# A change to a kernel

A Trainium2 kernel in raw Bass. Each change is traced through the code before it is run; then its result is given, and at the end why.

## The inputs

From the reference program:

~~~python
kernel_name = 'mk_gps_d1_gnn_r8_327e21'
~~~

The reference program's inputs, by name, type and shape:

~~~text
x: float32 [6250, 256]
src: int32 [100000]
dst: int32 [100000]
edge_type_3: int32 [100000]
node_type_4: int32 [6250]
L0_gnn_W_Q: float32 [3, 4, 8, 32, 32]
L0_gnn_W_K: float32 [3, 4, 8, 32, 32]
L0_gnn_W_V: float32 [3, 4, 8, 32, 32]
L0_gnn_W_E: float32 [3, 3, 8, 32, 32]
L0_gnn_mu: float32 [3, 8, 3]
L0_gnn_Wo: float32 [3, 256, 256]
L0_gnn_bo: float32 [3, 256]
L0_gnn_ln1_g: float32 [3, 256]
L0_gnn_ln1_b: float32 [3, 256]
L0_gnn_ln2_g: float32 [3, 256]
L0_gnn_ln2_b: float32 [3, 256]
L0_gnn_w1: float32 [3, 256, 1024]
L0_gnn_b1: float32 [3, 1024]
L0_gnn_w2: float32 [3, 1024, 256]
L0_gnn_b2: float32 [3, 256]
L0_gnn_out_g: float32 [256]
L0_gnn_out_b: float32 [256]
L0_mix_wq: float32 [256, 256]
L0_mix_wk: float32 [256, 256]
L0_mix_wv: float32 [256, 256]
L0_mix_wo: float32 [256, 256]
L0_mix_bo: float32 [256]
L0_mix_ln_k_g: float32 [64]
L0_mix_ln_k_b: float32 [64]
L0_mix_ln_v_g: float32 [64]
L0_mix_ln_v_b: float32 [64]
L0_ffn_Wr: float32 [256, 8]
L0_ffn_br: float32 [8]
L0_ffn_W1: float32 [8, 256, 256]
L0_ffn_b1: float32 [8, 256]
L0_ffn_g1: float32 [8, 256]
L0_ffn_be1: float32 [8, 256]
L0_ffn_m1: float32 [8, 256]
L0_ffn_v1: float32 [8, 256]
L0_ffn_W2: float32 [8, 256, 256]
L0_ffn_b2: float32 [8, 256]
L0_ffn_g2: float32 [8, 256]
L0_ffn_be2: float32 [8, 256]
L0_ffn_m2: float32 [8, 256]
L0_ffn_v2: float32 [8, 256]
L0_ffn_Wo: float32 [8, 256, 256]
L0_ffn_bo: float32 [8, 256]
~~~

## The kernel

This version passes the check below. Parts that the changes do not touch are left out, as marked.

~~~python
from contextlib import ExitStack, contextmanager
import numpy as np
import concourse.bass as bass
from concourse import mybir
ALU = mybir.AluOpType
ACT = mybir.ActivationFunctionType
F32 = mybir.dt.float32
BF16 = mybir.dt.bfloat16
I32 = mybir.dt.int32
AX = mybir.AxisListType.X
P = 128
N, E, D = 6250, 100000, 256
L, H, HD, TN, TE = 3, 8, 32, 4, 3
FF = 4 * D
NX, HE = 8, 256
MH, MD = 4, 64
CH = 512
NCH = -(-N // CH)
NB = CH // P
NP = NCH * CH
BLK = -(-N // P)
TILES = 784
EP = TILES * P
V = TILES + BLK - 1
VP = 104
VJ = V // VP
SC = 16
VK = V // SC
RW = D + H
# ... lines 30 to 37 stand in the diff
    return bass.ds(start, size)
@contextmanager
def stage(nc, name, names, pool_dmas=False):
    with ExitStack() as ctx:
        s = {n: ctx.enter_context(nc.semaphore(f"{name}_{n}")) for n in names.split()}
        with nc.Block() as block:
            yield block, s
        with nc.Block() as clear:
            if pool_dmas:
                @clear.gpsimd
                def _(pool):
                    pool.dma_reset()
                    for x in s.values():
                        pool.sem_clear(x)
            else:
                @clear.sync
                def _(sp):
                    for x in s.values():
                        sp.sem_clear(x)
class Arena:
    def __init__(self, tensor, words):
        self.tensor, self.words, self.at = tensor, words, 0
    def take(self, shape, dtype=F32, parts=P):
# ... lines 61 to 63 left out
        ap = self.tensor[0:parts, self.at:self.at + words]
        self.at += words
        assert self.at <= self.words, (self.at, self.words)
# ... lines 67 to 76 left out
def along(ap, axis, count):
    ap = ap.unsqueeze(axis)
# ... lines 79 to 81 left out
def build_constants(nc, k):
    with stage(nc, "const", "filled made ident") as (block, s):
# ... lines 84 to 106 left out
def build_visits(nc, k, src, dst, edge_type, node_type, dram):
# ... lines 108 to 120 left out
    with stage(nc, "tiles", "edges comb_last made comb_made reach stored_comb stored_reach types shifted typed") as (block, s):
        @block.sync
        def _(sp):
            for to, of in ((src_t, src), (dst_t, dst), (et_t, edge_type)):
                sp.dma_start(to[0:T, :], of.rearrange("(p f) -> p f", p=T)).then_inc(s["edges"], 16)
# ... lines 126 to 141 left out
        def _(dve):
            dve.wait_ge(s["edges"], 48)
# ... lines 144 to 153 left out
            dve.tensor_tensor(reach[0:T], blk_f[0:T], tile_no[0:T], ALU.add).then_inc(s["reach"], 1)
# ... lines 155 to 159 left out
    with stage(nc, "visits", "reach below count index got rel m1 m2 stored tile off turned copied last", True) as (block, s):
        @block.sync
        def _(sp):
# ... lines 163 to 167 left out
            for end in (0, 1 + V * P):
                sp.dma_start(dram.key[end:end + 1].unsqueeze(0), k.minus_col[1:2, 0:1]).then_inc(s["stored"], 16)
            with nc.allow_non_contiguous_dma(reason="once, a word per visit"):
                sp.dma_start(dram.blocks_i.rearrange("(j p) -> p j", p=VP), block_i[0:VP]).then_inc(s["stored"], 16)
# ... lines 172 to 174 left out
        def _(dve):
            dve.wait_ge(s["reach"], 16)
            for j in range(VJ):
# ... lines 178 to 182 left out
                dve.tensor_reduce(tile_of[0:VP, j:j + 1], below[0:VP], AX, ALU.add).then_inc(s["count"], 1)
            dve.wait_ge(s["count"], VJ)
            dve.tensor_copy(tile_idx[0:VP], tile_of[0:VP]).then_inc(s["index"], 1)
            dve.tensor_tensor(block_of[0:VP], visit_no[0:VP], tile_of[0:VP], ALU.subtract).then_inc(s["tile"], 1)
            dve.wait_ge(s["tile"], 1)
            dve.tensor_copy(block_i[0:VP], block_of[0:VP])
            dve.tensor_scalar(block_off[0:VP], block_of[0:VP], -float(P), None, ALU.mult).then_inc(s["off"], 1)
# ... lines 190 to 192 left out
            dve.tensor_tensor(keyrel[0:VP], dst_v, along(block_off[0:VP], 2, P), ALU.add).then_inc(s["rel"], 1)
# ... lines 194 to 197 left out
            dve.tensor_tensor(key[0:VP], dst_v, over[0:VP], ALU.add).then_inc(s["m2"], 1)
# ... lines 199 to 201 left out
            dve.tensor_tensor(key[0:VP], key[0:VP], over[0:VP], ALU.add).then_inc(s["last"], 1)
            for n, to in enumerate((k.idx_key, k.keycol)):
                for half in range(2):
                    dve.wait_ge(s["turned"], 2 * n + half + 1)
                    dve.tensor_copy(to[:, half * 4 * VP:(half + 1) * 4 * VP],
# ... lines 207 to 215 left out
        def _(pe):
            pe.wait_ge(s["got"], 16 * VJ)
            pe.wait_ge(s["rel"], 1)
            for n in range(2):
                for half in range(2):
                    for q in range(4):
                        j = half * 4 + q
                        of = got[0:VP, j, 0:P] if n == 0 else keyrel[0:VP, j, :]
                        t = pe.transpose(k.psum[:, 2 * n + half, q * VP:(q + 1) * VP], of, k.ident[0:VP, 0:VP])
                    t.then_inc(s["turned"], 1)
    a = Arena(k.arena, k.words)
    blocks_all = a.take([V])
    key_run = a.take([VK, P + 2])
# ... lines 229 to 239 stand in the diff
                             ).then_inc(s["keys"], 16)
# ... lines 241 to 246 stand in the diff
            by_quad = blocks_all[0:1, :].rearrange("p (n q) -> p n q", q=4)
# ... lines 248 to 258 stand in the diff
            dve.tensor_scalar(k.breaks[:, :, :], differ, -BIG, None, ALU.mult).then_inc(s["pen"], 1)
            dve.wait_ge(s["pen"], 1)
            for n in range(2):
                dve.tensor_reduce(edge[n], k.breaks[:, :, n:n + P], AX, ALU.min).then_inc(s["edges"], 1)
            for n in range(2):
                for half in range(2):
                    dve.wait_ge(s["turned"], 2 * n + half + 1)
                    dve.tensor_copy(k.edges[0:H, n].rearrange("p w v -> p v w")[:, half * H:(half + 1) * H],
                                    k.psum[0:H, 2 * n + half, 0:H * VK].rearrange("p (v w) -> p v w", v=H))
            dve.wait_ge(s["first"], 1)
            dve.tensor_copy(k.first_key[0:H, :], k.psum[0:H, 4, 0:VK])
        @block.tensor
        def _(pe):
            for n in range(2):
                pe.wait_ge(s["edges"], n + 1)
                for v in range(SC):
                    t = pe.matmul(k.psum[0:H, 2 * n + v // H, (v % H) * VK:(v % H + 1) * VK],
                                  k.ident[:, v * H:(v + 1) * H], edge[n], start=True, stop=True)
                    if v % H == H - 1:
                        t.then_inc(s["turned"], 1)
            pe.matmul(k.psum[0:H, 4, 0:VK], k.ones[0:1, 0:H], k.keycol[0:1, 0:V:SC], start=True, stop=True
                      ).then_inc(s["first"], 1)
# ... lines 281 to 291 left out
def norm_rows(dve, s, tag, n, x, out, moments, rstd, scale=None, shift=None):
    dve.wait_ge(s[f"{tag}_rstd"], n)
    for q in range(NB):
        ins = dve.tensor_scalar(out[:, q, :], x[:, q, :], moments[:, q, 0:1], rstd[:, q:q + 1],
                                ALU.subtract, ALU.mult)
    ins.then_inc(s[f"{tag}_unit"], 1)
    if scale is not None:
# ... lines 299 to 301 left out
        dve.tensor_tensor(out, out, along(shift, 1, NB), ALU.add).then_inc(s[f"{tag}_shifted"], 1)
# ... lines 303 to 305 left out
def inverse_root(pool, s, tag, n, moments, rstd, eps, minus_half):
    step = lambda name: s[f"{tag}_{name}"]
    pool.wait_ge(step("moments"), n)
    pool.tensor_tensor(rstd, moments[:, :, 1], eps, ALU.add).then_inc(step("eps"), 1)
# ... lines 310 to 323 left out
def build_input_norm(nc, k, x, dram):
    a = Arena(k.arena, k.words)
    rows = a.take([NP // P, D])
    unit, stats, moments, rstd = ([a.take(shape) for _ in range(2)] for shape in ([NB, D], [NB, 6], [NB, 2], [NB]))
    eps, minus_half = a.take([NB]), a.take([NB])
    with stage(nc, "innorm", "loaded stored0 stored1 consts passed " + norm_sems("ln")) as (block, s):
        s_stored = [s["stored0"], s["stored1"]]
        @block.sync
        def _(sp):
            sp.dma_start(rows, x.rearrange("(b p) d -> p b d", p=P)).then_inc(s["loaded"], 16)
# ... lines 334 to 341 left out
        def _(dve):
            def chunk(c):
                return rows[:, ds(c * NB, NB), :]
            def measure(c, b):
                norm_moments(dve, s, "ln", c + 1, chunk(c), stats[b], moments[b])
# ... lines 347 to 351 left out
            dve.wait_ge(s["loaded"], 16)
# ... lines 353 to 363 left out
def build_type_weights(nc, k, w, layer, weights):
# ... lines 365 to 370 left out
    with stage(nc, "typew", "loaded turned copied merged") as (block, s):
        @block.sync
        def _(sp):
            for t in range(TN):
                part = slice(t * HD, (t + 1) * HD)
                for of, to in ((w["W_Q"], weights[part, :, 0:HD]), (w["W_V"], weights[part, :, HD:2 * HD]),
                               (w["W_K"], wk[part])):
                    sp.dma_start(to, of[ds(layer, 1), t].rearrange("a h d e -> (a d) h e")).then_inc(s["loaded"], 16)
        @block.scalar
        def _(act):
            for e in range(TE):
                act.dma_start(we[:, :, e, :],
                              w["W_E"][ds(layer, 1), e].rearrange("a h d e -> (a d) h e")).then_inc(s["loaded"], 16)
            act.dma_start(mu, w["mu"][ds(layer, 1)].rearrange("a h t -> (a h t)").partition_broadcast(P)
                          ).then_inc(s["loaded"], 16)
        @block.tensor
        def _(pe):
            pe.wait_ge(s["loaded"], 16 * (3 * TN + TE + 1))
            for h in range(H):
                t = pe.transpose(k.psum[0:HD, h // 4, (h % 4) * P:(h % 4 + 1) * P], wk[:, h, :], k.ident[:, :])
            t.then_inc(s["turned"], 1)
# ... lines 392 to 397 left out
        def _(dve):
            dve.wait_ge(s["turned"], 1)
            dve.tensor_copy(wkT, k.psum[0:HD, 0:2, :].rearrange("p b (h n) -> p (b h) n", n=P)).then_inc(s["copied"], 1)
            dve.wait_ge(s["merged"], 1)
            dve.wait_ge(s["loaded"], 16 * (3 * TN + TE + 1))
# ... lines 403 to 407 left out
def build_rows(nc, k, weights, dram):
# ... lines 409 to 416 left out
    with stage(nc, "rows", names, True) as (block, s):
# ... lines 418 to 427 left out
        def _(sp):
            def step(n, b, i, one, two):
                sp.wait_ge(s["evac_lo"], n + 3)
                sp.wait_ge(s["evac_hi"], n + 3)
                rows = dram.rows[ds(n * P * TE, P * TE), :].rearrange("(p e) d -> p e d", e=TE)
                sp.dma_start(rows[:, :, 0:D], k_row[b].rearrange("p (e d) -> p e d", e=TE)).then_inc(s_k[b], 16)
                sp.dma_start(rows[:, :, D:KV], along(v_row[b], 1, TE)).then_inc(s_v[b], 16)
# ... lines 435 to 437 left out
            for b in range(2):
                sp.wait_ge(s_k[b], 16 * ((BLK + 1 - b) // 2))
                sp.wait_ge(s_v[b], 16 * ((BLK + 1 - b) // 2))
        @block.gpsimd
        def _(pool):
            def load(n, b):
                pool.dma_start(x[b], dram.state[ds(n * P, P), :]).then_inc(s_x[b], 16)
# ... lines 445 to 451 left out
            for b in range(2):
                pool.wait_ge(s_x[b], 16 * ((BLK + 1 - b) // 2))
        @block.vector
        def _(dve):
# ... lines 456 to 462 left out
            def step(n, b, i, one, two):
                if two:
                    dve.wait_ge(s["turned"], n + 1)
# ... lines 466 to 474 left out
        def _(act):
            def copy(n, b):
                act.wait_ge(s["turned"], n + 1)
                act.copy(placedT[b].rearrange("p h n -> p (h n)"),
                         k.psum[:, 0:2, :].rearrange("p a b -> p (a b)")).then_inc(s["copied"], 1)
            def step(n, b, i, one, two):
                if one:
                    act.wait_ge(s["multiplied"], n)
                    copy(n + 1, 1 - b)
# ... lines 484 to 486 left out
                move(act.copy, n, b, 0)
                move(act.copy, n, b, 2).then_inc(s["evac_lo"], 1)
            copy(0, 0)
            in_slots(act, BLK, step)
        @block.tensor
        def _(pe):
            def turn(n, b):
# ... lines 494 to 497 left out
                t.then_inc(s["turned"], 1)
            def step(n, b, i, one, two):
                pe.wait_ge(s["copied"], n + 1)
                if one:
# ... lines 502 to 509 left out
            in_slots(pe, BLK, step)
# ... lines 511 to 514 left out
def build_edges(nc, k, w, layer, dram):
    a = Arena(k.arena, k.words)
    ring = a.take([4 * RING, KV + H])
    cols = [a.take([4 * P], BF16) for _ in range(4)]
    away = [a.take([4 * P], BF16) for _ in range(2)]
    pick_t = [a.take([4, P]) for _ in range(2)]
    pick = [a.take([4, P]) for _ in range(2)]
    scores = [a.take([P]) for _ in range(2)]
    floor, both, ahead, most, less = a.take([P]), a.take([2 * P]), a.take([P]), a.take([P]), a.take([P])
    ends, heads, enter = a.take([2, SC]), a.take([2, SC]), a.take([2])
# ... lines 525 to 531 stand in the diff
    def keys(n):
# ... lines 533 to 541 stand in the diff
        " ".join([f"kv{j}" for j in range(RING)] + [f"cols{j}" for j in range(4)])
    with stage(nc, "edges", names, True) as (block, s):
        s_kv, s_cols = [s[f"kv{j}"] for j in range(RING)], [s[f"cols{j}"] for j in range(4)]
        @block.sync
        def _(sp):
            def load_cols(n):
                if n >= 4:
                    sp.wait_ge(s["pick_t"], n - 3)
                sp.dma_start(cols[n % 4], dram.keyrow[4 * n:4 * n + 4, :].rearrange("v s -> (v s)")
# ... lines 551 to 554 left out
            lay = ds(layer, 1)
            for n, to in vec.items():
                sp.dma_start(to, w[n][lay, :].rearrange("a d -> (a d)").partition_broadcast(P)).then_inc(s["weights_in"], 16)
# ... lines 558 to 562 left out
            for n in range(4, NQ):
# ... lines 564 to 566 left out
        def _(pool):
            for n in range(NQ):
                if n >= RING:
                    pool.wait_ge(s["summed"], 2 * (n - RING) + 2)
                for q in range(4):
                    m = 4 * n + q
                    pool.indirect_dma_start(
                        out=slots(n)[:, q, 0:KV], out_offset=None, in_=dram.rows,
                        in_offset=bass.IndirectOffsetOnAxis(ap=k.idx_key[:, m:m + 1], axis=0)
# ... lines 576 to 598 stand in the diff
                    act.activation(decay[0:H], gap[0:H], ACT.Exp, scale=-1.0).then_inc(s["decay"], 1)
                act.wait_ge(s["less"], c + 1)
                first = 4 * c % RING
                split = min(4, RING - first)
                for lo, hi in ((0, split), (split, 4)):
                    if lo < hi:
                        at = 4 * ((first + lo) % RING)
                        ins = act.activation(ring[:, at:at + 4 * (hi - lo), KV:KV + H],
                                             less[:, lo * 4 * H:hi * 4 * H].rearrange("p (v h) -> p v h", h=H),
# ... lines 608 to 623 stand in the diff
                for q in range(4):
# ... lines 625 to 651 stand in the diff
                if c:
                    pe.wait_ge(s["chained"], 2 * c)
                pe.matmul(k.psum[0:H, MISC, ends_at:ends_at + 2 * SC], k.sel[:, :], ends.rearrange("p a v -> p (a v)"),
                          start=True, stop=True).then_inc(s["chain_in"], 1)
            def to_visits(c):
                pe.wait_ge(s["chained"], 2 * c + 2)
                if c:
                    pe.wait_ge(s["masked"], c)
                pe.matmul(k.psum[:, MISC, heads_at:heads_at + SC], k.sel_back[0:H, :], k.forward[0:H, SC * c:SC * c + SC],
                          start=True, stop=True)
                pe.matmul(k.psum[:, MISC, heads_at + SC:heads_at + 2 * SC], k.sel_back[0:H, :],
                          backward[c % 2][0:H, 1:SC + 1], start=True, stop=True).then_inc(s["handed"], 1)
            def turn_most(c):
                pe.wait_ge(s["most"], c + 1)
                if c:
                    pe.wait_ge(s["less"], c)
                pe.transpose(k.psum[:, MISC, most_at:most_at + P], most, k.ident[:, :]).then_inc(s["most_t"], 1)
            def make_factor(c):
                pe.wait_ge(s["diag"], c)
                if c >= 2:
                    pe.wait_ge(s["rescaled"], c - 1)
                pe.matmul(k.psum[:, MISC, factor_at:factor_at + H], hot[0:H], diag[0:H], start=True, stop=False)
# ... lines 674 to 695 stand in the diff
                if n >= 2:
                    dve.wait_ge(s["summed"], 2 * (n - 2) + 2)
                dve.tensor_tensor(pick[n % 2], along(k.iota_row[:, :], 1, 4),
                                  along(k.keycol[:, 4 * n:4 * n + 4], 2, P), ALU.is_equal).then_inc(s["picked"], 1)
            def multiply(n):
                dve.wait_ge(s["expanded"], n + 1)
                dve.wait_ge(s_kv[n % RING], 64 * (n // RING + 1))
                b = 2 * (n % 2)
                dve.tensor_tensor(keys(n), k.psum[:, b:b + 2, :].rearrange("p b (q d) -> p (b q) d", d=D), keys(n),
                                  ALU.mult).then_inc(s["multiplied"], 1)
            def reduce(n):
                dve.wait_ge(s["multiplied"], n + 1)
                at = (n % 4) * 4 * H
                dve.tensor_reduce(scores[n // 4 % 2][:, at:at + 4 * H].rearrange("p (q h) -> p q h", h=H),
                                  keys(n).rearrange("p q (h d) -> p q h d", h=H), AX, ALU.add).then_inc(s["reduced"], 1)
            def weigh(p):
                n = p // 2
                if p % 8 == 0:
                    dve.wait_ge(s["weights"], n // 4 + 1)
                rows = pair_of(p)[:, :, D:KV].rearrange("p q (h d) -> p q h d", h=H)
                dve.tensor_tensor(rows, rows, along(pair_of(p)[:, :, KV:KV + H], 3, HD), ALU.mult).then_inc(s["weighed"], 1)
            def add(p, block):
                dve.wait_ge(s["summed"], p + 1)
                if p:
                    dve.wait_ge(s["carried"], p)
                    dve.wait_ge(s["added"], p)
                if p % 8 == 0 and p:
                    dve.wait_ge(s["rescaled"], p // 8)
                row = k.sums[:, ds(block, 1), :].rearrange("p a n -> p (a n)")
                dve.scalar_tensor_tensor(row, row, k.started[:, p:p + 1], k.psum[:, A_BANK + p % 2, 0:RW],
                                         ALU.mult, ALU.add).then_inc(s["added"], 1)
            def rescale(c, block):
                dve.wait_ge(s["factor"], c)
                dve.wait_ge(s["carried"], 8 * c)
                dve.wait_ge(s["added"], 8 * c)
                row = k.sums[:, ds(block, 1), 0:D].rearrange("p a (h d) -> p (a h) d", h=H)
                dve.tensor_tensor(row, row, along(k.psum[:, MISC, factor_at:factor_at + H], 2, HD), ALU.mult)
                row = k.sums[:, ds(block, 1), D:RW].rearrange("p a h -> p (a h)")
                dve.tensor_tensor(row, row, k.psum[:, MISC, factor_at:factor_at + H], ALU.mult).then_inc(s["rescaled"], 1)
            def put_floor(c):
                dve.wait_ge(s["turned"], c + 1)
                dve.tensor_scalar(floor, k.psum[:, MISC, turned_at:turned_at + P], -1.0e9, None,
                                  ALU.max).then_inc(s["floored"], 1)
            def scan_tiles(c):
                dve.wait_ge(s["floored"], c + 1)
                dve.tensor_tensor_scan(both[:, 0:P], k.breaks[:, c, 0:P], floor, -BIG,
                                       ALU.add, ALU.max).then_inc(s["scanned"], 1)
                dve.tensor_tensor_scan(both[:, P:2 * P][:, ::-1], k.breaks[:, c, 1:P + 1][:, ::-1], floor[:, ::-1], -BIG,
                                       ALU.add, ALU.max).then_inc(s["scanned"], 1)
# ... lines 745 to 750 left out
            def chain(c):
                dve.wait_ge(s["chain_in"], c + 1)
                if c:
                    dve.wait_ge(s["chained"], 2 * c)
                dve.tensor_tensor_scan(k.forward[0:H, SC * c + 1:SC * c + SC + 1], k.edges[0:H, 0, c, :],
                                       k.psum[0:H, MISC, ends_at:ends_at + SC], k.forward[0:H, SC * c:SC * c + 1],
                                       ALU.add, ALU.max).then_inc(s["chained"], 1)
                if c >= 2:
                    dve.wait_ge(s["handed"], c - 1)
                dve.tensor_tensor_scan(backward[c % 2][0:H, 0:SC][:, ::-1], k.edges[0:H, 1, c, :][:, ::-1],
                                       k.psum[0:H, MISC, ends_at + SC:ends_at + 2 * SC][:, ::-1], -BIG,
                                       ALU.add, ALU.max).then_inc(s["chained"], 1)
            def mask_heads(c):
                dve.wait_ge(s["handed"], c + 1)
                dve.tensor_tensor(heads, along(k.own[:, :], 1, 2),
                                  k.psum[:, MISC, heads_at:heads_at + 2 * SC].rearrange("p (a v) -> p a v", a=2),
                                  ALU.mult).then_inc(s["masked"], 1)
            def enter_visits(c):
                dve.wait_ge(s["masked"], c + 1)
                dve.tensor_reduce(enter, heads, AX, ALU.add).then_inc(s["entered"], 1)
            def scan_forward(c):
                dve.wait_ge(s["entered"], c + 1)
                dve.tensor_tensor_scan(ahead, k.breaks[:, c, 0:P], floor, enter[:, 0:1],
                                       ALU.add, ALU.max).then_inc(s["forward"], 1)
            def scan_backward(c):
# ... lines 776 to 778 left out
                dve.tensor_tensor_scan(most[:, ::-1], k.breaks[:, c, 1:P + 1][:, ::-1], ahead[:, ::-1], enter[:, 1:2],
                                       ALU.add, ALU.max).then_inc(s["most"], 1)
            def subtract(c):
                dve.wait_ge(s["most_t"], c + 1)
                if c:
                    dve.wait_ge(s["weights"], c)
                dve.tensor_tensor(less, k.psum[:, MISC, most_at:most_at + P], scores[c % 2],
                                  ALU.subtract).then_inc(s["less"], 1)
            def measure_gap(c):
# ... lines 788 to 790 left out
                dve.scalar_tensor_tensor(gap[0:H], most[0:H, 0:1], k.forward[0:H, SC * c:SC * c + 1], k.breaks[0:H, c, 0:1],
                                         ALU.subtract, ALU.subtract).then_inc(s["gap"], 1)
# ... lines 793 to 797 left out
                                  ALU.not_equal).then_inc(s["hot"], 1)
            def make_diag(c):
                dve.wait_ge(s["decay"], c)
                if c >= 2:
                    dve.wait_ge(s["factor"], c - 1)
                dve.wait_ge(s["hot"], 2 * c)
                dve.tensor_scalar(diag[0:H], k.ident[0:H, 0:H], decay[0:H, 0:1], None, ALU.mult).then_inc(s["diag"], 1)
            dve.memset(k.sums[:, 0:2, :], 0.0).then_inc(s["cleared"], 1)
            dve.memset(k.forward[0:H, 0:1], -BIG).then_inc(s["cleared"], 1)
# ... lines 807 to 855 stand in the diff
    pass
class Dram:
    pass
def setup(nc, ctx):
    k, dram = Kept(), Dram()
    def sb(name, shape, dtype=F32):
        return ctx.enter_context(nc.sbuf_tensor(name, shape, dtype))
    k.ident = sb("ident", [P, P])
    k.iota_row = sb("iota_row", [P, P])
    k.minus_col = sb("minus_col", [P, 1])
    k.ones = sb("ones", [P, H])
    k.zeros = sb("zeros", [P, RW], BF16)
    k.own = sb("own", [P, SC])
    k.sel = sb("sel", [P, H])
    k.sel_back = sb("sel_back", [H, P])
    k.first_key = sb("first_key", [H, VK])
# ... lines 872 to 878 stand in the diff
    k.forward = sb("forward", [H, V + 1])
    k.table = sb("table", [P, NCH * NB, RW])
    k.sums, k.queries = k.table[:, :, :], k.table[:, 2:, 0:D]
    k.tail_words = 6160
    k.tail = sb("tail", [P, k.tail_words])
    k.words = 24000
    k.arena = ctx.enter_context(nc.sbuf_tensor("arena", [P, k.words], F32))
    k.psum = ctx.enter_context(nc.psum_tensor("psum", [P, 8, 512], F32))
    def dr(name, shape, dtype=F32):
        return nc.dram_tensor(f"scratch_{name}", shape, dtype, kind="Internal").ap()
    dram.comb = dr("comb", (TILES, 2 * P))
    dram.reach = dr("reach", (TILES,))
    dram.keyrow = dr("keyrow", (V, P), BF16)
    dram.key = dr("key", (V * P + 2,))
    dram.blocks_i = dr("blocks_i", (V,), I32)
    dram.blocks_f = dr("blocks_f", (V,))
    dram.state = dr("state", (NP, D))
    dram.xn = dr("xn", (NP, D))
    dram.rows = dr("rows", (BLK * P * TE, KV))
    return k, dram
def transpose_chunk(pe, k, banks, rows, blocks=NB):
    for f in range(2):
        for q in range(blocks):
            t = pe.transpose(k.psum[:, banks + f, q * P:(q + 1) * P], rows[:, q, f * P:(f + 1) * P], k.ident[:, :])
    return t
def two_banks(k, bank):
    return k.psum[:, bank:bank + 2, :].rearrange("p a (b d) -> p (a b) d", d=D)
def copy_turned(act, k, bank, to):
    return act.copy(to.rearrange("p f n -> p (f n)"), k.psum[:, bank:bank + 2, :].rearrange("p a n -> p (a n)"))
def build_layer_tail(nc, k, dram):
    a = b = Arena(k.arena, k.words)
    sums = k.sums
# ... lines 911 to 920 left out
    with stage(nc, "tail", "consts state total inverse mean turned1 copied1 "
# ... lines 922 to 954 left out
        def _(dve):
            def average(c):
                rows = sums[:, ds(c * NB, NB), 0:D].rearrange("p q (h d) -> p q h d", h=H)
                dve.wait_ge(s["mean"], c)
                dve.tensor_scalar(total, sums[:, ds(c * NB, NB), D:RW], 1e-10, None, ALU.add).then_inc(s["total"], 1)
# ... lines 960 to 965 left out
            def first_norm(c):
                dve.wait_ge(s["attended"], c + 1)
                dve.wait_ge(s["state"], 16 * c + 16)
                dve.tensor_tensor(y, two_banks(k, 2), state, ALU.add).then_inc(s["added1"], 1)
                dve.wait_ge(s["added1"], c + 1)
                dve.tensor_tensor(y, y, along(vec["bo"], 1, NB), ALU.add).then_inc(s["biased1"], 1)
# ... lines 972 to 974 left out
            def residual(c):
                dve.wait_ge(s["ln1_shifted"], c + 1)
                dve.tensor_tensor(rest, unit, along(vec["b2"], 1, NB), ALU.add).then_inc(s["rest"], 1)
            def layers(c, one, two):
# ... lines 979 to 984 left out
                dve.tensor_tensor(y2, two_banks(k, 4), rest, ALU.add).then_inc(s["added2"], 1)
# ... lines 986 to 996 left out
        def _(pe):
# ... lines 998 to 1011 left out
            def first(c, j):
# ... lines 1013 to 1065 left out
def build_linear_attention(nc, k, w, mixed, experts, dram):
# ... lines 1067 to 1072 left out
    rows, rowsT = [a.take([D]) for _ in range(2)], a.take([2, P])
    kvs, square = [a.take([2 * MH, MD]) for _ in range(2)], a.take([2 * MH, MD])
    sums, mean, var, rstd = (a.take([2 * MH]) for _ in range(4))
    eps, minus_half, mask = a.take([2 * MH]), a.take([2 * MH]), a.take([BLK])
    zeros, paired, first = a.take([P]), a.take([2, P]), a.take([2, D])
    with stage(nc, "mixkv", "weights experts turned copied loaded0 loaded1 xturned xcopied projected summed mean centred squared "
# ... lines 1079 to 1081 left out
        def _(sp):
            for to, n in ((wq, "wq"), (wk, "wk"), (wv, "wv"), (wo, "wo")):
                sp.dma_start(to, w[n].rearrange("(f p) n -> p f n", p=P)).then_inc(s["weights"], 16)
            for to, n in zip(g, ("ln_k_g", "ln_k_b", "ln_v_g", "ln_v_b")):
                sp.dma_start(to, w[n].partition_broadcast(P)).then_inc(s["weights"], 16)
            def load(n, b):
                sp.dma_start(rows[b], dram.xn[ds(n * P, P), :]).then_inc(s_loaded[b], 16)
# ... lines 1089 to 1094 left out
            for to, n in zip(experts_at, ("W1", "W2", "Wo")):
                sp.dma_start(to, experts[n].rearrange("e (f p) n -> p (e f) n", p=P)).then_inc(s["experts"], 16)
# ... lines 1097 to 1099 left out
        def _(pool):
# ... lines 1101 to 1104 left out
            pool.affine_select(out=mask, in_=mask, compare_op=ALU.is_ge, fill=0.0, base=N - 1,
                               pattern=[[-P, BLK]], channel_multiplier=-1).then_inc(s["mask"], 1)
            with pool.Fori(0, BLK) as b:
                pool.wait_ge(s["var"], b + 1)
                pool.tensor_tensor(rstd, var, eps, ALU.add).then_inc(s["eps"], 1)
# ... lines 1110 to 1112 left out
        def _(pe):
# ... lines 1114 to 1119 left out
            t.then_inc(s["turned"], 1)
# ... lines 1121 to 1148 left out
        def _(act):
            act.wait_ge(s["turned"], 1)
# ... lines 1151 to 1153 left out
            act.copy(woT, k.psum[:, 2, :].rearrange("p (f n) -> p f n", f=2)).then_inc(s["copied"], 1)
            def copy(n):
                act.wait_ge(s["xturned"], n + 1)
                act.wait_ge(s["projected"], n)
                act.copy(rowsT.rearrange("p f n -> p (f n)"), k.psum[:, 3, 0:2 * P]).then_inc(s["xcopied"], 1)
# ... lines 1159 to 1172 left out
        def _(dve):
            dve.memset(zeros, 0.0).then_inc(s["zeroed"], 1)
# ... lines 1175 to 1178 left out
            def centre(n, b):
# ... lines 1180 to 1182 left out
                dve.tensor_reduce(sums, out, AX, ALU.add).then_inc(s["summed"], 1)
                dve.wait_ge(s["summed"], n + 1)
                dve.tensor_scalar(mean, sums, 1.0 / MD, None, ALU.mult).then_inc(s["mean"], 1)
# ... lines 1186 to 1188 left out
                dve.tensor_tensor(kvs[b], out, along(mean, 2, MD), ALU.subtract).then_inc(s["centred"], 1)
            def variance(n):
                dve.wait_ge(s["squared"], n + 1)
                dve.tensor_reduce(sums, square, AX, ALU.add).then_inc(s["spread"], 1)
                dve.wait_ge(s["spread"], n + 1)
                dve.tensor_scalar(var, sums, 1.0 / MD, None, ALU.mult).then_inc(s["var"], 1)
# ... lines 1195 to 1244 left out
def build_experts(nc, k, w, x, mixed, mix_bo, gnn_g, gnn_b, out_dram, dram):
# ... lines 1246 to 1298 left out
    with stage(nc, "experts", "x xn state turned copied mixed summed1 summed2 summed3 turned2 copied2 routed lbias most less exp "
# ... lines 1300 to 1328 left out
        def _(pe):
# ... lines 1330 to 1351 left out
            def first(c, e):
# ... lines 1353 to 1402 left out
        def _(act):
# ... lines 1404 to 1418 left out
            def first(c, e):
# ... lines 1420 to 1448 left out
        def _(dve):
# ... lines 1450 to 1469 left out
            def weigh(c):
                dve.wait_ge(s["routed"], c + 1)
                dve.tensor_tensor(logits, k.psum[:, 6, 0:NB * NX].rearrange("p (q e) -> p q e", q=NB),
                                  along(br, 1, NB), ALU.add).then_inc(s["lbias"], 1)
                dve.wait_ge(s["lbias"], c + 1)
                dve.tensor_reduce(most, logits, AX, ALU.max).then_inc(s["most"], 1)
                dve.wait_ge(s["most"], c + 1)
                dve.tensor_tensor(logits, logits, along(most, 2, NX), ALU.subtract).then_inc(s["less"], 1)
                dve.wait_ge(s["exp"], c + 1)
                dve.tensor_reduce(gsum, logits, AX, ALU.add).then_inc(s["gsum"], 1)
                dve.wait_ge(s["gsum"], c + 1)
                dve.reciprocal(ginv, gsum).then_inc(s["ginv"], 1)
# ... lines 1482 to 1509 left out
        k, dram = setup(nc, ctx)
# ... lines 1511 to 1530 left out
_PADDED = {"x": (NP, 0), "node_type_4": (NP, 0), "src": (EP, 0), "edge_type_3": (EP, 0), "dst": (EP, BLK * P - 1)}
def kernel(**inputs):
# ... lines 1533 to 1536 left out
    for name in _NAMES:
        a = np.ascontiguousarray(inputs[name])
        if name in _PADDED:
            rows, fill = _PADDED[name]
# ... lines 1541 to 1547 left out
~~~

## The check

Each version is built for the chip and then run in the instruction-level simulator with its race detector on. The run must end, and the outputs must be finite and agree with the reference within bounds. A version can fail by a data race, a semaphore race, a deadlock, NaN or inf, wrong values, a read of memory that it has not written, or a refusal by the build. The simulator fills memory that was never written with NaN and refuses most reads of bytes that still belong to an earlier tile.

## Change 1, to the kernel above

~~~diff
--- before.py
+++ after.py
@@ -30,8 +30,10 @@
 KV = 2 * D
 NQ = V // 4
 RING = 9
-LAG = 6
+LAG = 7
+ROWS = NQ + LAG + 1
 BIG = 1.0e30
+A_BANK, B_BANK, MISC = 4, 6, 7
 assert VJ * VP == V and SC * VK == V and NQ * 4 == V and SC == 16 and TILES % 112 == 0 and EP >= E
 TJ = TILES // 112
 def ds(start, size):
@@ -229,11 +231,12 @@
     differ = a.take([VK, P + 1], BF16)
     edge = [a.take([VK]) for _ in range(2)]
     step_f = a.take([NQ, 2])
-    with stage(nc, "runs", "blocks keys differ pen edges turned steps banks rows first loaded") as (block, s):
+    with stage(nc, "runs", "cleared blocks keys differ pen edges turned steps banks rows first loaded") as (block, s):
         @block.sync
         def _(sp):
             sp.dma_start(blocks_all, dram.blocks_f.partition_broadcast(P)).then_inc(s["blocks"], 16)
-            sp.dma_start(k.visit_row[0:1, :, 0:4], dram.blocks_i.rearrange("(n q) -> n q", q=4).unsqueeze(0)
+            sp.wait_ge(s["cleared"], 1)
+            sp.dma_start(k.visit_row[0:1, 0:NQ, 0:4], dram.blocks_i.rearrange("(n q) -> n q", q=4).unsqueeze(0)
                          ).then_inc(s["loaded"], 16)
             for v in range(SC):
                 sp.dma_start(key_run[v * H:(v + 1) * H], spread(dram.key, v * P, [0, H], [SC * P, VK], [1, P + 2])
@@ -241,6 +244,7 @@
             sp.wait_ge(s["loaded"], 16)
         @block.vector
         def _(dve):
+            dve.memset(k.visit_row[0:1, :, :], A_BANK).then_inc(s["cleared"], 1)
             dve.wait_ge(s["blocks"], 16)
             dve.memset(k.started[:, 0:1], 0.0)
             dve.tensor_tensor(k.started[:, 1:V // 2], blocks_all[:, 2:V:2], blocks_all[:, 1:V - 1:2], ALU.is_equal)
@@ -248,11 +252,12 @@
             dve.tensor_tensor(step_f[0:1], by_quad[:, :, 1:4:2], by_quad[:, :, 0:4:2], ALU.subtract).then_inc(s["steps"], 1)
             dve.wait_ge(s["steps"], 1)
             for pair in range(2):
-                dve.tensor_scalar(step_f[0:1, :, pair], step_f[0:1, :, pair], float(2 - pair), float(4 + pair),
+                dve.tensor_scalar(step_f[0:1, :, pair], step_f[0:1, :, pair], float(B_BANK - A_BANK - pair),
+                                  float(A_BANK + pair),
                                   ALU.mult, ALU.add).then_inc(s["banks"], 1)
             dve.wait_ge(s["banks"], 2)
             dve.wait_ge(s["loaded"], 16)
-            dve.tensor_copy(k.visit_row[0:1, :, 4:6], step_f[0:1])
+            dve.tensor_copy(k.visit_row[0:1, LAG + 1:, 4:6], step_f[0:1])
             dve.wait_ge(s["keys"], 16 * SC)
             dve.tensor_tensor(differ, key_run[:, :, 0:P + 1], key_run[:, :, 1:P + 2], ALU.not_equal).then_inc(s["differ"], 1)
             dve.wait_ge(s["differ"], 1)
@@ -525,7 +530,6 @@
     backward = [a.take([SC + 1]) for _ in range(2)]
     gap, decay, diag = a.take([1]), a.take([1]), a.take([H])
     hot, cold = a.take([P]), a.take([P])
-    A_BANK, B_BANK, MISC = 4, 6, 7
     turned_at, ends_at, heads_at, most_at, factor_at = 0, P, P + 32, P + 64, 2 * P + 64
     def slots(n):
         return ring[:, 4 * (n % RING):4 * (n % RING) + 4, :]
@@ -533,9 +537,10 @@
         return slots(n)[:, :, 0:D]
     def pair_of(p):
         return slots(p // 2)[:, 2 * (p % 2):2 * (p % 2) + 2, :]
-    def loaded(engine, n, places, low=0, high=BLK - 1):
+    def loaded(engine, n, places):
         return nc.values_load_multi_w_load_instructions(
-            k.visit_row[0:1, n, places], engines=(engine,), min_val=low, max_val=high)[1]
+            k.visit_row[0:1, n, places], engines=(engine,), min_val=0, max_val=BLK - 1,
+            skip_runtime_bounds_check_because="a visit's block is its number less its tile's, 0 to BLK - 1")[1]
     names = "away pick_t expanded multiplied reduced weighed picked summed added carried cleared weights_in " \
         "turned floored scanned spread chain_in chained handed masked entered forward most most_t less weights " \
         "gap decay hot diag factor rescaled " + \
@@ -576,23 +581,21 @@
                     ).then_inc(s_kv[n % RING], 16)
         @block.scalar
         def _(act):
-            def choose_t(n):
+            def measure(n):
                 act.wait_ge(s_cols[n % 4], 16 * (n // 4 + 1))
                 if n >= 2:
                     act.wait_ge(s["pick_t"], n - 1)
                 act.activation(away[n % 2], cols[n % 4], ACT.Abs, bias=k.minus_col[:, 0:1]).then_inc(s["away"], 1)
+            def choose_t(n):
                 act.wait_ge(s["away"], n + 1)
                 if n >= 2:
                     act.wait_ge(s["expanded"], n - 1)
                 act.activation(pick_t[n % 2].rearrange("p v s -> p (v s)"), away[n % 2], ACT.Relu,
                                bias=k.ones[:, 0:1], scale=-1.0).then_inc(s["pick_t"], 1)
-            def carry(n):
-                blocks = loaded(mybir.EngineType.Activation, n, slice(0, 4, 2))
-                for pair in range(2):
-                    p = 2 * n + pair
-                    act.wait_ge(s["summed"], p + 1)
-                    act.copy(k.sums[:, 1:, :][:, ds(blocks[pair], 1), :].rearrange("p a n -> p (a n)"),
-                             k.psum[:, B_BANK, 0:RW]).then_inc(s["carried"], 1)
+            def carry(p, block):
+                act.wait_ge(s["summed"], p + 1)
+                act.copy(k.sums[:, 1:, :][:, ds(block, 1), :].rearrange("p a n -> p (a n)"),
+                         k.psum[:, B_BANK, 0:RW]).then_inc(s["carried"], 1)
             def exponents(c):
                 if c:
                     act.wait_ge(s["gap"], c)
@@ -608,16 +611,22 @@
                                              ACT.Exp, scale=-1.0)
                 ins.then_inc(s["weights"], 1)
             for n in range(-2, NQ + LAG):
-                if n >= 6 and (n - 6) % 4 == 0 and (n - 6) // 4 < VK:
-                    exponents((n - 6) // 4)
+                old, c = n - LAG, (n - 6) // 4
+                if n + 2 < NQ:
+                    measure(n + 2)
+                if n >= 6 and (n - 6) % 4 == 0 and c < VK:
+                    exponents(c)
+                if old >= 0:
+                    carry(2 * old, blocks[0])
                 if n + 2 < NQ:
                     choose_t(n + 2)
-                if 0 <= n - LAG < NQ:
-                    carry(n - LAG)
+                if old >= 0:
+                    carry(2 * old + 1, blocks[1])
+                if 0 <= old + 1 < NQ:
+                    blocks = loaded(mybir.EngineType.Activation, old + 1, slice(0, 4, 2))
         @block.tensor
         def _(pe):
-            def expand(n):
-                blocks = loaded(mybir.EngineType.PE, n, slice(0, 4))
+            def expand(n, blocks):
                 pe.wait_ge(s["pick_t"], n + 1)
                 if n >= 2:
                     pe.wait_ge(s["multiplied"], n - 1)
@@ -625,27 +634,26 @@
                     t = pe.matmul(k.psum[:, 2 * (n % 2) + q // 2, (q % 2) * D:(q % 2 + 1) * D], pick_t[n % 2][:, q, :],
                                   k.queries[:, ds(blocks[q], 1), :].rearrange("p a d -> p (a d)"), start=True, stop=True)
                 t.then_inc(s["expanded"], 1)
-            def gather_up(n):
-                banks = loaded(mybir.EngineType.PE, n, slice(4, 6), A_BANK, B_BANK)
-                pe.wait_ge(s["picked"], n + 1)
-                for pair in range(2):
-                    p = 2 * n + pair
-                    pe.wait_ge(s["weighed"], p + 1)
-                    if p >= 2:
-                        pe.wait_ge(s["added"], p - 1)
-                    rows = pair_of(p)[:, :, D:KV + H]
-                    pe.matmul(k.psum[:, A_BANK + pair, 0:RW], pick[n % 2][:, 2 * pair, :],
-                              rows[:, 0], start=True, stop=True)
-                    if p:
-                        pe.wait_ge(s["carried"], p)
-                    pe.matmul(k.psum[:, B_BANK, 0:RW], k.zeros[0:1, 0:P], k.zeros[0:1, :], start=True, stop=True)
-                    pe.matmul(k.psum[:, ds(banks[pair], 1), 0:RW].rearrange("p a n -> p (a n)"),
-                              pick[n % 2][:, 2 * pair + 1, :], rows[:, 1],
-                              start=False, stop=True, skip_group_check=True).then_inc(s["summed"], 1)
+            def gather_up(p, bank):
+                n, pair = divmod(p, 2)
+                bank = nc.s_assert_within(bank, A_BANK, B_BANK, skip_runtime_bounds_check_because="written as one of "
+                                          "A_BANK, A_BANK + 1 and B_BANK")
+                if pair == 0:
+                    pe.wait_ge(s["picked"], n + 1)
+                pe.wait_ge(s["weighed"], p + 1)
+                if p >= 2:
+                    pe.wait_ge(s["added"], p - 1)
+                rows = slots(n)[:, 2 * pair:2 * pair + 2, D:KV + H]
+                pe.matmul(k.psum[:, A_BANK + pair, 0:RW], pick[n % 2][:, 2 * pair, :], rows[:, 0], start=True, stop=True)
+                if p:
+                    pe.wait_ge(s["carried"], p)
+                pe.matmul(k.psum[:, B_BANK, 0:RW], k.zeros[0:1, 0:P], k.zeros[0:1, :], start=True, stop=True)
+                pe.matmul(k.psum[:, ds(bank, 1), 0:RW].rearrange("p a n -> p (a n)"), pick[n % 2][:, 2 * pair + 1, :],
+                          rows[:, 1], start=False, stop=True, skip_group_check=True).then_inc(s["summed"], 1)
             def turn_scores(c):
                 pe.wait_ge(s["reduced"], 4 * c + 4)
-                if c:
-                    pe.wait_ge(s["floored"], c)
+                if c >= 2:
+                    pe.wait_ge(s["rescaled"], c - 1)
                 pe.transpose(k.psum[:, MISC, turned_at:turned_at + P], scores[c % 2], k.ident[:, :]).then_inc(s["turned"], 1)
             def to_heads(c):
                 pe.wait_ge(s["spread"], c + 1)
@@ -674,22 +682,29 @@
                 pe.matmul(k.psum[:, MISC, factor_at:factor_at + H], cold[0:H], k.ident[0:H, 0:H],
                           start=False, stop=True).then_inc(s["factor"], 1)
             pe.wait_ge(s["cleared"], 1)
+            row = loaded(mybir.EngineType.PE, 0, slice(0, 6))
             for n in range(-1, NQ + LAG):
+                old = n - LAG
+                c, at = divmod(n - 3, 4)
+                has = 0 <= c < VK
+                if old >= 0:
+                    gather_up(2 * old, row[4])
+                if has and at == 2:
+                    to_visits(c)
+                if old >= 0:
+                    gather_up(2 * old + 1, row[5])
                 if n + 1 < NQ:
-                    expand(n + 1)
-                c, at = divmod(n - 3, 4)
-                if at == 0 and 0 <= c < VK:
+                    expand(n + 1, row)
+                if n + 2 < ROWS:
+                    row = loaded(mybir.EngineType.PE, n + 2, slice(0, 6))
+                if has and at == 0:
                     turn_scores(c)
-                if at == 1 and 0 <= c < VK:
+                if has and at == 1:
                     to_heads(c)
-                if at == 2 and 0 <= c < VK:
+                if has and at == 2:
                     turn_most(c)
-                if at == 3 and 1 <= c < VK:
+                if has and at == 3 and c:
                     make_factor(c)
-                if 0 <= n - LAG < NQ:
-                    gather_up(n - LAG)
-                if at == 1 and 0 <= c < VK:
-                    to_visits(c)
         @block.vector
         def _(dve):
             def choose(n):
@@ -807,49 +822,50 @@
             for b in backward:
                 dve.memset(b[0:H, SC:SC + 1], -BIG).then_inc(s["cleared"], 1)
             dve.wait_ge(s["cleared"], 4)
-            for n in range(NQ + LAG + 1):
-                old = n - LAG - 1
+            for n in range(NQ + LAG):
+                old = n - LAG
                 c, at = divmod(n, 4)
                 c -= 1
                 has = 0 <= c < VK
-                if 0 <= old < NQ:
-                    blocks = loaded(mybir.EngineType.DVE, old, slice(0, 4, 2))
-                    if old % 4 == 0 and old:
-                        rescale(old // 4, blocks[0])
-                    add(2 * old, blocks[0])
+                if old >= 0:
+                    weigh(2 * old)
+                    weigh(2 * old + 1)
                 if has and at == 0:
                     put_floor(c)
                 if has and at == 1:
-                    mask_heads(c)
+                    chain(c)
+                if has and at == 2:
+                    subtract(c)
                 if n < NQ:
                     multiply(n)
+                if old >= 0:
+                    blocks = loaded(mybir.EngineType.DVE, old, slice(0, 4, 2))
                 if has and at == 0:
                     scan_tiles(c)
                 if has and at == 1:
-                    enter_visits(c)
+                    mask_heads(c)
                 if has and at == 2 and c:
                     make_diag(c)
-                if 0 <= old < NQ:
-                    add(2 * old + 1, blocks[1])
-                if has and at == 1:
-                    scan_forward(c)
                 if n < NQ:
                     reduce(n)
                 if has and at == 0:
                     spread_ends(c)
                 if has and at == 1:
+                    enter_visits(c)
+                if old >= 0:
+                    if old % 4 == 0 and old:
+                        rescale(old // 4, blocks[0])
+                    add(2 * old, blocks[0])
+                if has and at == 1:
+                    scan_forward(c)
+                if 0 <= old + 1 < NQ:
+                    choose(old + 1)
+                if has and at == 1:
                     scan_backward(c)
-                if 0 <= n - LAG < NQ:
-                    weigh(2 * (n - LAG))
-                    weigh(2 * (n - LAG) + 1)
-                if has and at == 0:
-                    chain(c)
+                if old >= 0:
+                    add(2 * old + 1, blocks[1])
                 if has and at == 1 and c:
                     measure_gap(c)
-                if 0 <= n - LAG + 1 < NQ:
-                    choose(n - LAG + 1)
-                if has and at == 1:
-                    subtract(c)
             dve.wait_ge(s["carried"], V // 2)
             dve.memset(k.sums[:, BLK:, :], 0.0)
 class Kept:
@@ -872,7 +888,7 @@
     k.idx_key = sb("idx_key", [P, V], I32)
     k.keycol = sb("keycol", [P, V])
     k.started = sb("started", [P, V // 2])
-    k.visit_row = sb("visit_row", [1, NQ, 6], I32)
+    k.visit_row = sb("visit_row", [1, ROWS, 6], I32)
     k.onehot = sb("onehot", [P, NCH * NB, TN])
     k.breaks = sb("breaks", [P, VK, P + 1], BF16)
     k.edges = sb("edges", [H, 2, VK, SC], BF16)
~~~

### Trace

1. The diff, in order.
- Constants: `LAG` 6 to 7, new `ROWS = NQ + LAG + 1`, bank names made global.
- Runs stage: new semaphore `cleared`, a memset of `visit_row`, the block DMA restricted to rows `0:NQ`, the banks copied to rows `LAG + 1:`.
- `loaded`: one range, runtime check skipped.
- ACT: `choose_t` split into `measure` and `choose_t`; `carry` per pair, blocks loaded one trip early.
- PE: one six-word `row` per trip, `gather_up` per pair, `turn_scores` waits on `rescaled` in place of `floored`, `to_visits` moved.
- DVE: loop reordered.
- `visit_row` has `ROWS` rows.

2. Sizes. BLK = 49, V = 832, NQ = 208, VK = 52, ROWS = 216. `visit_row[0:1, LAG + 1:, 4:6]` has 216 - 8 = 208 rows, equal to `step_f`. The multiplier `B_BANK - A_BANK - pair` is 2 - pair and the addend is 4 + pair, so a step of 0 gives 4 or 5 and a step of 1 gives 6.

3. Are the rows written before being read, and in order? The DVE memset covers all 216 rows and increments `cleared`; SP waits for 1 and then loads words 0:4. The DVE waits `loaded` 16 before its copy to words 4:6. Rows 0 to 7 keep bank 4, and rows 208 to 215 keep block 4. Nothing is unwritten, and the accesses are ordered.

4. Does each bank reach its own quad? PE trip n uses the row loaded for index n+1. The bank of quad old = n-7 is stored at old+8 = n+1, which matches. Trip -1 uses row 0 for `expand(0)`. Trip 7 uses row 8 for quad 0. Trip 214 uses row 215, loaded at trip 213 since 215 < 216. `expand(n + 1, row)` takes blocks from row n+1. The range 0 to 48 admits banks 4 to 6, and `s_assert_within` narrows it for PSUM.

5. Block registers elsewhere. ACT loads quad 0 at n = 6 and uses it at n = 7; the last load is quad 207 at n = 213, used at 214. The DVE loads before `rescale` and `add` in the same trip. Both are consistent.

6. SBUF space, bytes per partition. Table 54912, tail 24640, arena 96000: 175552. Ident, iota, minus_col, ones, zeros, own, sel, sel_back: 2196. First_key 208, idx_key and keycol 6656, started 1664, visit_row 5184, onehot 832, breaks 13416, edges 3328, forward 3332. The total is 212368; rounding each to 32 bytes adds about 112. The Trainium skill's SBUF page leaves about 208 KiB after descriptor scratch. It fits with a few hundred bytes to spare.

7. Does the ring of 9 still work with lag 7? The gather for quad n waits `summed` 2(n-9)+2, made on PE trip n-2. `multiply(n)` is on DVE trip n. PE trip n-2 needs `weighed` from DVE trip n-2 and `picked` from trip n-3. No cycle arises. `exponents(c)` at ACT trip 4c+6 rewrites slots of quads up to 4c-6, while ACT has already waited for `summed` of quad 4c-2.

8. Does the score chain close? For chunk c:
- `reduce(4c+3)` on DVE trip 4c+3, then `turn_scores` at the end of PE 4c+3.
- `put_floor`, `scan_tiles`, `spread_ends` on DVE 4c+4, `to_heads` at the end of PE 4c+4.
- `chain` early on DVE 4c+5, `to_visits` between the two gathers of PE 4c+5. The first gather needs `weighed`, issued before `chain`.
- `mask_heads` to `scan_backward` on DVE 4c+5. `add(2 * old)` between them needs only the first gather, issued before `to_visits`. `turn_most` follows at the end of PE 4c+5.
- `subtract` on DVE 4c+6, `exponents` on ACT 4c+6, `weigh(8c)` on DVE 4c+7.
`multiply(4c+5)` needs `expand(4c+5)` from PE 4c+4. No wait points forward.

9. The rescaling side. `measure_gap(c)` ends DVE 4c+5; ACT 4c+6 makes `decay`; `make_diag` on DVE 4c+6 waits `decay` c. ACT reaches `exponents` after `carry` of quad 4c-2, whose gathers are on PE 4c+5 and need only DVE through 4c+5. `make_factor` ends PE 4c+6 and `rescale(c)` is on DVE 4c+7. It waits `carried` 8c, from quad 4c-1 on ACT 4c+6. This closes.

10. MISC, bank 7: does dropping the `floored` wait let PE write while the DVE reads? The Trainium skill's PSUM page says two engines on one bank and quadrant collide even at disjoint columns, so every reader counts.
- `turn_scores(c)` waits `reduced` 4c+4. `put_floor(c-1)` on trip 4c is already complete, because `scan_tiles(c-1)` waited `floored`. `subtract(c-1)` on trip 4c+2 precedes that reduce in the strict FIFO.
- `rescale(c-1)` on trip 4c+3 comes after that reduce. The new wait `rescaled` c-1 covers it for c >= 2. For c = 1 there is no `rescale(0)`, since `old` must be nonzero.
- `to_heads` waits `spread`, after the floor read and the rescale. `to_visits` waits `chained` 2c+2. `turn_most` waits `most`, after `mask_heads`.
- `make_factor(c)` waits `diag` c, issued after `subtract(c)` on the same trip.
Each write is behind the last read.

11. Banks 4 to 6. Pair p writes A_BANK+p%2 after `added` p-1, which covers `add(p-2)`; bank 6 is zeroed after `carried` p. `picked` is waited only for pair 0, but the same quad's `pick` serves pair 1 on the same engine. `choose(old + 1)` waits `summed` 2·old, so the old reader is finished.

12. Sums and queries share the table: queries row b is sums row b+2. `carry` writes sums row block+1, the query of block-1. Later `expand` calls read blocks no smaller than block, so no live query is lost. `add(p)` waits `carried` p and `added` p, and the first add after a rescale waits `rescaled`. The two writers stay ordered.

13. ACT `away[n % 2]` is rewritten after `pick_t` n-1, so its reader n-2 is done; `choose_t` waits `away` n+1. `scores[c % 2]` is next written at trip 4c+8, after `subtract(c)` at 4c+6. `less` is guarded by `weights` c. `gap` is rewritten after `make_diag(c-1)` waited for the `decay` that read it.

14. Loop ends. On the DVE chunk 51 gets its last steps at trips 208 to 210 and `rescale(51)` at 211; trip 214 handles quad 207. PE `make_factor(51)` is at trip 210. `exponents(51)` is at ACT trip 210. All counts reach the final `carried` 416.

15. Waits inside `spread_ends`, before `scan_backward` and before `measure_gap` are left out; their relative order on the DVE is unchanged except that `chain` and `subtract` move one trip later, which the PE order above allows.

16. The riskiest access is `turn_scores` writing bank 7 near `rescale`'s read; `pe.wait_ge(s["rescaled"], c - 1)` closes it. The row offset of eight also agrees at both ends. No fault emerged, so the forecast is a pass, with remaining doubt over register use and the hidden waits.

Verdict before the run: it passes the check (chance of passing: 83 in 100).

### Result

The version passed the check. It also gave the right result on a Trainium2 chip.

## Why change 1 passed

A near version failed with a data race:

~~~text
PsumBankConflict: PSUM bank conflict (core 0): PE WRITE(psum) and the earlier DVE READ(psum) both use PSUM bank 7, partitions 0-31, and nothing orders them: the earlier instruction is DVE instruction #499 and engine PE is only synchronized with DVE instructions through #497.
Prior Instruction I-28241 : DVE TensorTensor out=[dt.float32@table_set:R[DVE_tmp_28246][[13728, 128], [1, 8]]] in=[dt.float32@table_set:R[DVE_tmp_28246][[13728, 128], [1, 8]], dt.float32@psum_set+3904:[[4096, 128], [1, 8]]] op=AluOpType.mult  update:S[edges_rescaled]++1
[cut]
~~~

From that version to this one:

~~~diff
--- before.py
+++ after.py
@@ -653,6 +653,6 @@
             def turn_scores(c):
                 pe.wait_ge(s["reduced"], 4 * c + 4)
-                if c:
-                    pe.wait_ge(s["floored"], c)
+                if c >= 2:
+                    pe.wait_ge(s["rescaled"], c - 1)
                 pe.transpose(k.psum[:, MISC, turned_at:turned_at + P], scores[c % 2], k.ident[:, :]).then_inc(s["turned"], 1)
             def to_heads(c):
~~~

The easiest place to break is PSUM bank `MISC` (7), where `turn_scores(c)` writes on PE while `rescale(c - 1)` reads the factor columns on DVE. With `LAG` 7, both `reduce(4c + 3)` and `rescale(c - 1)` fall on DVE trip 4c + 3, and the new loop issues `reduce` first. Hence `pe.wait_ge(s["reduced"], 4 * c + 4)` can pass while the rescale is still to come. `floored` c marks only `put_floor(c - 1)`, on trip 4c, so it orders nothing about the rescale.

The near version kept that wait. Its message names the DVE read as the 8-wide `mult` that increments `edges_rescaled`, instruction #499, with PE synchronized only through #497. The PE writer is not named; it is likely the transpose in `turn_scores`. The change puts `pe.wait_ge(s["rescaled"], c - 1)` in its place. Rescales start at chunk 1, so the count c - 1 is reached exactly when `rescale(c - 1)` completes, and c = 1 needs no wait.

In the kernel before the change, `rescale` stood ahead of `reduce` in the same trip, so `reduced` covered it. The rule is in the message and in the Trainium skill's PSUM page: two engines may not touch one bank and quadrant at once, even at disjoint columns.

The trace in hindsight. The forecast was right. Step 10 decided it: it placed `rescale(c-1)` on trip 4c+3 after the reduce and found that `rescaled` c-1 closes the gap. Step 15 rested on waits in left-out lines; the passing run settles that those hidden waits neither deadlock nor race in the simulator. It also settles the doubt over register use, since the version was built. The chip's right result was reported separately and does not rest on the simulator pass.

To carry over. When a reordering moves a PSUM reader behind the instruction whose semaphore used to cover it, recheck every other engine's access to that bank, at any columns, for a wait that covers the moved reader.
